# A change to a kernel

A Trainium2 kernel in raw Bass. Each change is traced through the code before it is run; then its result is given, and at the end why.

## The inputs

From the reference program:

~~~python
kernel_name = 'mk_xattn_ffn_d2_seqx_r4_8f97bb'
~~~

The reference program's inputs, by name, type and shape:

~~~text
x: float32 [32, 128, 256]
ctx_1024: float32 [32, 128, 256]
itok_BxS2_0_31: int32 [32, 128]
mask_BxS2_ff1: float32 [32, 128]
L0_xattn_Wq: float32 [256, 256]
L0_xattn_bq: float32 [256]
L0_xattn_Wk: float32 [256, 256]
L0_xattn_bk: float32 [256]
L0_xattn_Wv: float32 [256, 256]
L0_xattn_bv: float32 [256]
L0_xattn_Wo: float32 [256, 256]
L0_xattn_bo: float32 [256]
L0_ffn_router_w: float32 [8, 256]
L0_ffn_w1: float32 [8, 1024, 256]
L0_ffn_w2: float32 [8, 256, 1024]
L0_ffn_expert_scale: float32 [8]
L1_xattn_Wq_c: float32 [256, 256]
L1_xattn_bq_c: float32 [256]
L1_xattn_Wk_s: float32 [256, 256]
L1_xattn_bk_s: float32 [256]
L1_xattn_Wv_s: float32 [256, 256]
L1_xattn_bv_s: float32 [256]
L1_xattn_Wq_s: float32 [256, 256]
L1_xattn_bq_s: float32 [256]
L1_xattn_Wk_c: float32 [256, 256]
L1_xattn_bk_c: float32 [256]
L1_xattn_Wv_c: float32 [256, 256]
L1_xattn_bv_c: float32 [256]
L1_xattn_Wg: float32 [256, 512]
L1_xattn_bg: float32 [256]
L1_ffn_Wg: float32 [256, 8]
L1_ffn_bg: float32 [8]
L1_ffn_W1: float32 [8, 256, 1024]
L1_ffn_W2: float32 [8, 256, 1024]
L1_ffn_W3: float32 [8, 1024, 256]
~~~

## The kernel

This version passes the check below. Parts that the changes do not touch are left out, as marked.

~~~python
from contextlib import ExitStack
import concourse.bass as bass
import concourse.mybir as mybir
ALU = mybir.AluOpType
ACT = mybir.ActivationFunctionType
AX = mybir.AxisListType
F32, F16, I32, U32 = mybir.dt.float32, mybir.dt.float16, mybir.dt.int32, mybir.dt.uint32
P = 128
NB = 32
D = 256
DC = D // P
HEADS, HD = 16, 16
# ... lines 13 to 15 left out
F = 1024
# ... lines 17 to 25 left out
CAP = int(T / E * 1.25)
SPARE1 = E * CAP
CBLK = CAP // P
X_SCALE, W_SCALE, H_SCALE = 64.0, 1024.0, 64.0
M_SCALE = 16.0
# ... lines 31 to 35 left out
def build(nc, a, out):
    with ExitStack() as ctx:
        SHARED, WEIGHTS, WORK = 14 * 1024, E * CH0 * 2 * F * 2, 67424
        map_begin = (nc.sbuf_base + 31) // 32 * 32
        nc.bump_sbuf(SHARED + WEIGHTS + WORK)
        def region(at, size):
            end = [map_begin + at, map_begin + at + size]
            def place(name, shape, dt=F32):
                n = 2 if dt == F16 else 4
                for k in shape[1:]:
                    n *= k
                t = nc.alloc_sbuf_tensor_at(name, shape, dt, offset=end[0])
                end[0] += (n + 31) // 32 * 32
                assert end[0] <= end[1], (name, end)
                return t
            return place
        sb = region(0, SHARED)
        owned = []
        def sem(name):
            s = nc.alloc_semaphore(name=name)
            owned.append(s)
            return s
        psem = sem
# ... lines 59 to 70 left out
        regions = sb("region", [P, 2, E])
# ... lines 72 to 75 left out
        ctxT = sb("ctxT", [P, 2, DC, P])
# ... lines 77 to 79 left out
        psum = ctx.enter_context(nc.psum_tensor("psum", [P, 8, 512], F32))
# ... lines 81 to 95 left out
        s_const = sem("const_loaded")
# ... lines 97 to 103 left out
        def ctx_tile(b):
            t = a["ctxT"][b:b + 1] if isinstance(b, int) else a["ctxT"][bass.ds(b, 1)]
            return t.rearrange("a p c t -> (a p) c t")
# ... lines 107 to 109 left out
        def due(v):
            return not isinstance(v, int) or v > 0
# ... lines 112 to 117 left out
        def load_sems(name):
            return [sem(f"{name}_p{i}") for i in range(2)]
# ... lines 120 to 126 left out
        a_left, a_cleared = sem("a_left"), sem("a_cleared")
        scat = [sem(f"a_scat{i}") for i in range(4)]
        x3_st, row_st = load_sems("x3_st"), sem("row_st")
# ... lines 130 to 136 left out
        f_ld, turn_done, turn_out, col_done, col_out, fold_done, fold_out = sem("f_load"), *(psem(f"f_{n}") for n in (
            "turn", "turno", "col", "colo", "fold", "foldo"))
        kept = len(owned)
        SC = D ** -0.5
        flat = lambda t: t[:, :, :].rearrange("p c d -> p (c d)")
        bqc, bks, bqs, bkc = (score_b[:, i, :] for i in range(len(BN)))
        mc, ms = score_w["Wq_c"], score_w["Wq_s"]
# ... lines 144 to 179 left out
        def fold_act(act):
            act.wait_ge(col_done, 1)
            act.activation(bm[:, :, :].rearrange("p d c -> p (d c)"), psum[:, 2, 0:4], ACT.Copy, scale=SC)
            act.activation(consts[:, :], psum[:, 2, 4:10], ACT.Copy, scale=SC).then_inc(col_out, 1)
# ... lines 184 to 186 left out
        def first_attention():
            work = region(SHARED + WEIGHTS, A_WORK)
            stage = work("stage", [P, 2, F])
            def sa(name, shape, dt=F32):
                return work(name, shape, dt)
            NR, SB = 4, 3
# ... lines 193 to 203 left out
            DIG = 8
            NC = DIG + 3
# ... lines 206 to 236 left out
            kv_const, q_const, a_const = sem("kv_const"), sem("q_const"), sem("a_const")
            made, ident_ready, fill_ready, sel_steps, sel_ready, qb_ready = (psem(n) for n in (
                "made", "ident_ready", "fill_ready", "sel_steps", "sel_ready", "qb_ready"))
            bo_done, bo_ready, code_steps, code_ready, code_st, code_ld = (
                psem("bo_done"), psem("bo_ready"), psem("code_steps"), psem("code_ready"), sem("code_st"), load_sems("code_ld"))
            row_ld, rowf_ready, rowt_done, col_ready = sem("row_ld"), psem("rowf_ready"), psem("rowt_done"), psem("col_ready")
            x_ld, ctx_ld, mask_ld = [sem(f"x_ld{i}") for i in range(4)], load_sems("ctx_ld"), load_sems("mask_ld")
            x1_st, xs_st, stage_ld = load_sems("x1_st"), load_sems("xs_st"), load_sems("stage_ld")
# ... lines 245 to 251 left out
            s_done = [psem(f"s_done{i}") for i in range(NR)]
# ... lines 253 to 255 left out
            pv_done = [psem(f"pv_done{i}") for i in range(4)]
# ... lines 257 to 292 left out
            def nth(b):
                return 16 * (b // 2 + 1)
            def a_sync(sp):
                def load_x(b):
                    if inside(b):
# ... lines 298 to 301 left out
                        sp.dma_start(x8[:, b % 8, :], tile(a["x"], b)).then_inc(x_ld[b % 4], 16)
                def load_ctx(b):
                    if inside(b):
                        if due(b - 1):
                            sp.wait_ge(kv_done, b - 1)
                        sp.dma_start(ctxT[:, b % 2, :, :], ctx_tile(b)).then_inc(ctx_ld[b % 2], 16)
# ... lines 308 to 371 left out
                for p in range(2):
                    sp.wait_ge(x1_st[p], nth(NB - 2 + p))
                    sp.wait_ge(xs_st[p], nth(NB - 2 + p))
# ... lines 375 to 485 left out
            def a_act(act):
# ... lines 487 to 496 left out
                def normalise_x(b):
                    if inside(b):
                        act.wait_ge(n1_rstd, 3 * b + 3)
                        act.wait_ge(x_ld[b % 4], 16 * (b // 4 + 1))
                        if due(b):
                            act.wait_ge(xt_done, b)
                        act.activation(xn[:, :], x8[:, b % 8, :], ACT.Identity, bias=rstd1[:, b % 2, 1:2],
                                       scale=rstd1[:, b % 2, 0:1]).then_inc(xn_ready, 1)
# ... lines 505 to 549 left out
                def expo(b, r):
                    if inside(b):
# ... lines 552 to 554 left out
                        if due(b):
                            for j in range(4):
                                act.wait_ge(pv_done[j], b)
                        act.activation(pT[:, r, :, :].rearrange("p j q -> p (j q)"), psum[:, SB + r, :], ACT.Exp,
                                       bias=amc[:, b:b + 1]).then_inc(exp_done[r], 1)
                def pvT_out(b):
                    if inside(b):
                        for j in range(4):
                            act.wait_ge(pv_done[j], b + 1)
# ... lines 564 to 572 left out
                def high(b):
                    if inside(b):
                        act.wait_ge(stage_ld[b % 2], nth(b))
                        act.activation(piece(arena, b, 0), stage[:, b % 2, :], ACT.Copy, scale=W_SCALE).then_inc(stage_hi, 1)
                def normalise_x1(b):
                    if inside(b):
# ... lines 579 to 581 left out
                        if due(b - 1):
                            act.wait_ge(xs_st[p], nth(b - 2))
                            act.wait_ge(x2t_done, b - 1)
                        act.activation(xn2[:, p, :], xnew[:, p, :], ACT.Identity, bias=rstd2[:, p, 1:2],
                                       scale=rstd2[:, p, 0:1]).then_inc(xn2_ready, 1)
# ... lines 587 to 628 left out
            def a_pe(pe):
# ... lines 630 to 639 left out
                def scores(b):
                    if inside(b):
# ... lines 642 to 649 left out
                        for c in range(DC):
                            for e in range(2):
                                for r in range(NR):
# ... lines 653 to 656 left out
                                    if j == HB - 1:
                                        i.then_inc(s_done[r], 1)
# ... lines 659 to 682 left out
                def values(b):
                    if inside(b):
# ... lines 685 to 687 left out
                        for h in range(HEADS):
# ... lines 689 to 691 left out
                            if t == 3:
                                i.then_inc(pv_done[j], 1)
# ... lines 694 to 727 left out
                def project_kv(b):
                    if inside(b):
                        pe.wait_ge(ctx_ld[b % 2], nth(b))
# ... lines 731 to 744 left out
                        for c in range(DC):
                            i = pe.matmul(psum[:, 1, 256:512], ctxT[:, b % 2, c, :], wv[:, c, :], start=(c == 0), stop=(c == DC - 1))
# ... lines 747 to 827 left out
            def a_dve(dve, tables):
# ... lines 829 to 836 left out
                def stats1(b):
                    if inside(b):
                        dve.wait_ge(x_ld[b % 4], 16 * (b // 4 + 1))
# ... lines 840 to 846 left out
                def residual(b):
                    if inside(b):
# ... lines 849 to 851 left out
                        if due(b - 1):
                            dve.wait_ge(x1_st[p], nth(b - 2))
# ... lines 854 to 871 left out
                def maxima(b):
                    if inside(b):
                        if due(b):
                            dve.wait_ge(m_ready, b)
                        for r in range(NR):
                            dve.wait_ge(s_done[r], b + 1)
# ... lines 878 to 903 left out
                def low(b):
                    if inside(b):
                        dve.wait_ge(stage_hi, b + 1)
                        dve.scalar_tensor_tensor(out=piece(arena, b, 1), in0=stage[:, b % 2, :], scalar=W_SCALE,
# ... lines 908 to 1056 left out
        def first_experts():
            work = region(SHARED + WEIGHTS, STAGED + 41 * 1024)
            stage = work("b_tables", [P, 2, F])
            def sa(name, shape, dt=F32):
                return work("b_" + name, shape, dt)
# ... lines 1062 to 1068 left out
            NX, NT = 6, 4
# ... lines 1070 to 1073 left out
            xT = sa("xT", [P, NT, 2, DC, P], F16)
# ... lines 1075 to 1080 left out
            g_ld, i_ld = [sem(f"b_gather{i}") for i in range(NX)], [sem(f"b_ids{i}") for i in range(NX)]
            xT_ld = [sem(f"b_xT{i}") for i in range(NT)]
            hT_ld, y_st = load_sems("b_hT"), load_sems("b_store")
            hT_high, xT_high = sem("b_hT_high"), sem("b_xT_high")
            xhi_ready, xlo_ready, up_done, silu_done, hi_done, lo_done, down_done, y_ready = (psem(f"b_{n}") for n in (
                "xhi", "xlo", "up", "silu", "hi", "lo", "down", "y"))
            def nth(j, n=2):
                return 16 * (j // n + 1)
            def inside(j):
                return 0 <= j < N_B
            def b_pool(pool, clear, scaled):
                def load_ids(j):
                    if inside(j):
                        if j == FIRST:
                            pool.wait_ge(t_ready, 2)
                        if due(j - NX + 1):
                            pool.wait_ge(g_ld[j % NX], nth(j - NX, NX))
                        pool.indirect_dma_start(gi[:, j % NX, :], None, ids[0], bass.IndirectOffsetOnAxis(ap=ypos[:, j:j + 1], axis=0)
                                                ).then_inc(i_ld[j % NX], 16)
                def gather(j):
                    if inside(j):
# ... lines 1102 to 1104 left out
                        pool.wait_ge(i_ld[j % NX], nth(j, NX))
# ... lines 1106 to 1117 left out
                scaled(pool)
                for p in range(2):
                    pool.wait_ge(y_st[p], nth(N_B - 2 + (N_B + p) % 2))
# ... lines 1121 to 1175 left out
            def b_dve(dve):
                def low_x(j):
                    if inside(j):
                        p = j % NT
                        dve.wait_ge(xhi_ready, j + 1)
                        dve.scalar_tensor_tensor(out=x16[:, p, 1, :], in0=xg[:, j % NX, :], scalar=X_SCALE, in1=x16[:, p, 0, :],
# ... lines 1182 to 1194 left out
            def b_act(act, load_weights):
                def high_x(j):
                    if inside(j):
                        p = j % NT
                        act.wait_ge(g_ld[j % NX], nth(j, NX))
                        if due(j - NT + 1):
                            act.wait_ge(xT_ld[p], nth(j - NT, NT))
                        if j == NT:
                            act.wait_ge(xT_high, 16)
                        act.activation(x16[:, p, 0, :], xg[:, j % NX, :], ACT.Copy, scale=X_SCALE).then_inc(xhi_ready, 1)
                def silu(j):
                    if inside(j):
# ... lines 1207 to 1209 left out
                        for half in range(2):
                            act.wait_ge(up_done, 2 * j + half + 1)
                            act.activation(hid[:, p, half * 512:(half + 1) * 512], psum[:, 1 + 2 * p + half, :], ACT.Silu,
                                           scale=1.0 / (X_SCALE * W_SCALE)).then_inc(silu_done, 1)
                        act.wait_ge(silu_done, 2 * j + 2)
                        if due(j - 1):
                            act.wait_ge(hT_ld[p], nth(j - 2))
                        if j == 2:
                            act.wait_ge(hT_high, 16)
                        act.activation(h16[:, p, 0, :], hid[:, p, :], ACT.Copy, scale=H_SCALE).then_inc(hi_done, 1)
                def y_out(j):
                    if inside(j):
                        p = j % 2
                        act.wait_ge(down_done, j + 1)
                        if due(j - 1):
                            act.wait_ge(y_st[p], nth(j - 2))
                        act.activation(ys[:, p, :], psum[:, 6 + p, 0:D], ACT.Copy, scale=1.0 / (H_SCALE * W_SCALE)).then_inc(y_ready, 1)
                act.activation(hid[:, 0, 0:1], xn2T[:, 0, 0:1], ACT.Silu)
                for j in range(-4, N_B + 2):
# ... lines 1229 to 1231 left out
                    if j >= 14:
                        load_weights(act, j - 14)
            def b_pe(pe):
# ... lines 1235 to 1238 left out
                def up(j):
                    if inside(j):
# ... lines 1241 to 1246 left out
                        else:
                            pe.wait_ge(xT_ld[j % NT], nth(j, NT))
                        if due(j - 1):
                            pe.wait_ge(silu_done, 2 * (j - 1))
                        for half in range(2):
# ... lines 1252 to 1254 left out
                            for n, (px, pw, c) in enumerate(terms):
                                if j == 0 and half == 0 and n == 2 * DC:
                                    pe.wait_ge(xT_ld[0], 16)
                                i = pe.matmul(psum[:, 1 + 2 * p + half, :], xT[:, j % NT, px, c, :], weights(e, c, pw, half * 512, 512),
                                              start=(n == 0), stop=(n == len(terms) - 1))
                            i.then_inc(up_done, 1)
                def down(j):
                    if inside(j):
# ... lines 1263 to 1266 left out
                        else:
                            pe.wait_ge(hT_ld[p], nth(j))
# ... lines 1269 to 1277 left out
                                          start=(n == 0), stop=(n == len(terms) - 1))
                        i.then_inc(down_done, 1)
# ... lines 1280 to 1286 stand in the diff
                        if j == 0:
                            sp.wait_ge(xhi_ready, 1)
                            sp.dma_start_transpose(xT[:, 0, 0, :, :], x16[:, 0, 0, :]).then_inc(xT_high, 16)
                            sp.wait_ge(xlo_ready, 1)
                            sp.dma_start_transpose(xT[:, 0, 1, :, :], x16[:, 0, 1, :]).then_inc(xT_ld[0], 16)
                            return
                        sp.wait_ge(xlo_ready, j + 1)
                        if due(j - NT + 1):
                            sp.wait_ge(up_done, 2 * (j - NT + 1))
                        sp.dma_start_transpose(xT[:, p, :, :, :].rearrange("p h c t -> p (h c) t"),
                                               x16[:, p, :, :].rearrange("p h d -> p (h d)")).then_inc(xT_ld[p], 16)
                def transpose_h(j):
                    if inside(j):
                        p = j % 2
                        if j == 0:
                            sp.wait_ge(hi_done, 1)
                            sp.dma_start_transpose(hT[:, 0, 0, :, :], h16[:, 0, 0, :]).then_inc(hT_high, 16)
                            sp.wait_ge(lo_done, 1)
                            sp.dma_start_transpose(hT[:, 0, 1, :, :], h16[:, 0, 1, :]).then_inc(hT_ld[0], 16)
                            return
                        sp.wait_ge(lo_done, j + 1)
                        if due(j - 1):
                            sp.wait_ge(down_done, j - 1)
                        sp.dma_start_transpose(hT[:, p, :, :, :].rearrange("p h c t -> p (h c) t"),
                                               h16[:, p, :, :].rearrange("p h f -> p (h f)")).then_inc(hT_ld[p], 16)
                def store(j):
                    if inside(j):
                        sp.wait_ge(y_ready, j + 1)
                        sp.dma_start(tile(ys_d, j), ys[:, j % 2, :]).then_inc(y_st[j % 2], 16)
                for j in range(-3, N_B + 2):
                    transpose_h(j)
                    store(j - 2)
# ... lines 1319 to 1324 stand in the diff
        def second_attention():
            early, in_tables = region(SHARED + WEIGHTS + STAGED + 41 * 1024, A_WORK - STAGED - 41 * 1024), region(SHARED + WEIGHTS, STAGED)
            work = region(SHARED, 44 * 1024)
            def sa(name, shape, dt=F32):
                return work("c_" + name, shape, dt)
            def se(name, shape, dt=F32):
                return (in_tables if name in ("wg", "bv", "Wv_high") else early)("c_" + name, shape, dt)
            x6 = se("x6", [P, 6, D])
            wvc, wvs = se("Wv_c", [P, DC, D + 1]), se("Wv_s", [P, DC, D + 1])
            wg = se("wg", [P, 2 * DC, D])
            bg = se("bg", [P, DC])
            bv = se("bv", [P, 2, D + 1])
# ... lines 1337 to 1341 left out
            NY = 4
# ... lines 1343 to 1350 stand in the diff
            pr = sa("pr", [P, 2, P])
            prT = sa("prT", [P, 2, P])
# ... lines 1353 to 1361 left out
            gcum, gat = sa("gcum", [P, RG, E]), sa("gat", [P, RG, E])
# ... lines 1363 to 1369 stand in the diff
            ts_done, tc_done, ts_out, tc_out, vs_done, vc_done, vs_ready, vc_ready = (psem(f"c_{n}") for n in (
                "tsp", "tcp", "tso", "tco", "vsp", "vcp", "vs", "vc"))
            s_done, m_steps, m_ready, e_done, p_steps, p_ready, tp_done, pT_ready = (psem(f"c_{n}") for n in (
                "s", "ms", "m", "e", "ps", "p", "tp", "pT"))
            pv_done, both_ready, gate_done, th_ready, r_steps, r_ready, back_done, x3_ready = (psem(f"c_{n}") for n in (
# ... lines 1375 to 1393 left out
            def nth(b, n=2):
                return 16 * (b // n + 1)
            NL = 7
            def load_weights(eng, i):
                loads_ = [(wvc[:, :, 0:D], a["L1_Wv_c"]), (wvs[:, :, 0:D], a["L1_Wv_s"])]
                loads_ += [(wg[:, :, :], a["L1_Wg"]), (wr[:, :, :], a["L1_router"])]
                loads_ += [(bg[:, :], a["L1_bg"])]
                loads_ += [(bv[:, d, 0:D], a[f"L1_{n}"].partition_broadcast(P)) for d, n in enumerate(("bvc", "bvs"))]
# ... lines 1402 to 1406 left out
            def scaled(pool):
                pool.wait_ge(c_const, 16 * NL)
                pool.wait_ge(col_out, 1)
                for k, wt in enumerate((wvc, wvs)):
                    pool.tensor_copy(wt[:, :, D:D + 1].rearrange("p c a -> p (c a)"), consts[:, 2 * k:2 * k + 2])
                pool.tensor_copy(bv[:, :, D:D + 1].rearrange("p d a -> p (d a)"), consts[:, 4:6])
                pool.tensor_copy(gi[:, :, :], slots[:, :, :])
                pool.tensor_scalar(bg[:, :], bg[:, :], 0.5, None, ALU.mult).then_inc(c_cast, 1)
            def load_x1(sp, b):
                if inside(b):
                    if due(b - 5):
                        sp.wait_ge(x3_ready, b - 5)
# ... lines 1419 to 1432 stand in the diff
                        sp.wait_ge(x3_ready, b + 1)
# ... lines 1434 to 1439 left out
                for b in range(NB + 2):
# ... lines 1441 to 1447 stand in the diff
                    sp.wait_ge(x3_st[p], nth(NB - 2 + p))
                    sp.wait_ge(xs_st[p], nth(NB - 2 + p))
                for p in range(NS):
                    sp.wait_ge(scat[p], scattered(len(GROUPS) - NS + (p - len(GROUPS)) % NS))
            def c_pool(pool):
                bound = pool.to_reg(SPARE1 - 1)
                def gather(b):
                    if inside(b):
                        if b == 0:
                            pool.wait_ge(c_cast, 1)
                        if due(b - NY + 1):
                            pool.wait_ge(x2_ready, b - NY + 1)
                        for k in range(2):
                            pool.indirect_dma_start(yg[:, b % NY, k, :], None, ys_d, bass.IndirectOffsetOnAxis(ap=gi[:, b, k:k + 1], axis=0)
                                                    ).then_inc(yg_ld[b % NY], 16)
# ... lines 1463 to 1514 left out
                for p in range(2):
                    pool.wait_ge(x3_st[p], nth(NB - 2 + p))
                    pool.wait_ge(xs_st[p], nth(NB - 2 + p))
                for p in range(NS):
                    pool.wait_ge(scat[p], scattered(len(GROUPS) - NS + (p - len(GROUPS)) % NS))
            def c_act(act):
# ... lines 1521 to 1524 left out
                def normalise_x(b):
                    if inside(b):
# ... lines 1527 to 1529 left out
                        act.activation(xn[:, :], x6[:, b % 6, :], ACT.Identity, bias=rstd1[:, b % 2, 1:2], scale=rstd1[:, b % 2, 0:1]).then_inc(xn_ready, 1)
                def xnT_out(b):
                    if inside(b):
                        act.wait_ge(xt_done, b + 1)
                        if due(b - 1):
                            act.wait_ge(s_done, b - 1)
# ... lines 1536 to 1554 stand in the diff
                        if due(b):
                            act.wait_ge(p_ready, b)
# ... lines 1557 to 1560 left out
                def pT_out(b):
                    if inside(b):
                        act.wait_ge(tp_done, b + 1)
                        if due(b):
                            act.wait_ge(pv_done, b)
                        act.activation(prT[:, :, :].rearrange("p d k -> p (d k)"), psum[:, 4, 0:2 * P], ACT.Copy).then_inc(pT_ready, 1)
                def both_out(b):
                    if inside(b):
                        act.wait_ge(pv_done, b + 1)
# ... lines 1570 to 1572 left out
                def gate(b):
                    if inside(b):
# ... lines 1575 to 1577 left out
                        for c in range(DC):
                            i = act.activation(th[:, b % 2, c, :], psum[:, 6, c * P:(c + 1) * P], ACT.Tanh, bias=bg[:, c:c + 1], scale=0.5)
                        i.then_inc(th_ready, 1)
                def normalise_x3(b):
                    if inside(b):
                        p = b % 2
                        act.wait_ge(n2_rstd, 3 * b + 3)
                        if due(b - 1):
                            act.wait_ge(xs_st[p], nth(b - 2))
                            act.wait_ge(x2t_done, b - 1)
                        act.activation(xn2[:, p, :], xnew[:, p, :], ACT.Identity, bias=rstd2[:, p, 1:2],
                                       scale=rstd2[:, p, 0:1]).then_inc(xn2_ready, 1)
# ... lines 1590 to 1595 left out
                def second_exp(g):
                    n = GROUPS[g][1]
                    act.wait_ge(d_ready, g + 1)
# ... lines 1599 to 1607 stand in the diff
                for b in range(NB + 3):
# ... lines 1609 to 1615 stand in the diff
                    rows_out(b + 1)
                    pT_out(b)
# ... lines 1618 to 1620 left out
            def c_pe(pe):
# ... lines 1622 to 1624 left out
                def project(wt, src, at):
                    for o in range(DC):
                        for c in range(DC):
                            i = pe.matmul(psum[:, 0, at + o * P:at + (o + 1) * P], wt[:, c, o * P:(o + 1) * P], src[:, c, :],
                                          start=(c == 0), stop=(c == DC - 1))
                    return i
                def project_v(wt, src, bank):
                    for c in range(DC):
                        i = pe.matmul(psum[:, bank, 0:D + 1], src[:, c, :], wt[:, c, :], start=(c == 0), stop=(c == DC - 1))
# ... lines 1634 to 1646 stand in the diff
                        if due(b):
                            pe.wait_ge(xnT_ready, b)
# ... lines 1649 to 1653 left out
                def from_rows(b):
                    if inside(b):
                        p, parts = b % 2, [(c, px, pw) for c in range(DC) for px, pw in ((0, 0), (0, 1), (1, 0))]
                        pe.wait_ge(x_high, b + 1)
                        pe.wait_ge(x_low, b + 1)
                        pe.wait_ge(ts_out, b + 1)
                        for o in range(DC):
                            for k, (c, px, pw) in enumerate(parts):
                                i = pe.matmul(psum[:, 0, D + o * P:D + (o + 1) * P], mcs[:, pw, c, o * P:(o + 1) * P], x16[:, p, px, c, :],
                                              start=(k == 0), stop=(k == len(parts) - 1))
                        i.then_inc(tc_done, 1)
# ... lines 1665 to 1669 left out
                def scores(b):
                    if inside(b):
                        pe.wait_ge(ts_out, b + 1)
                        if due(b):
                            pe.wait_ge(e_done, b)
# ... lines 1675 to 1684 stand in the diff
                        pe.wait_ge(p_ready, b + 1)
                        pe.wait_ge(xnT_ready, min(b + 2, NB))
# ... lines 1687 to 1689 left out
                def values(b):
                    if inside(b):
                        pe.wait_ge(pT_ready, b + 1)
                        pe.wait_ge(vs_ready, b + 1)
                        pe.wait_ge(vc_ready, b + 1)
                        if due(b):
                            pe.wait_ge(both_ready, b)
# ... lines 1697 to 1703 stand in the diff
                        pe.wait_ge(both_ready, b + 1)
                        if due(b):
# ... lines 1706 to 1747 left out
                        i = pe.matmul(psum[:, 7, tot:tot + E], ones16[:, :], ghots16[:, j, :], start=(j == 0), stop=(j == n - 1))
                    i.then_inc(cnt_done, 1)
# ... lines 1750 to 1756 stand in the diff
                for b in range(NB + 3):
# ... lines 1758 to 1764 stand in the diff
                    transpose_p(b)
                    logits(b - 2)
# ... lines 1767 to 1769 left out
            def c_dve(dve):
# ... lines 1771 to 1773 left out
                def add_experts(b):
                    if inside(b):
                        x, rw = x6[:, b % 6, :], routew[:, b, :]
                        dve.wait_ge(yg_ld[b % NY], 2 * nth(b, NY))
                        dve.wait_ge(x_ld[b % 6], nth(b, 6))
                        if due(b - 1):
                            dve.wait_ge(n1_rstd, 3 * (b - 1))
                        dve.scalar_tensor_tensor(out=ytmp[:, :], in0=yg[:, b % NY, 0, :], scalar=rw[:, 0:1], in1=x,
                                                 op0=ALU.mult, op1=ALU.add).then_inc(x2_steps, 1)
                        dve.wait_ge(x2_steps, 2 * b + 1)
                        dve.scalar_tensor_tensor(out=x, in0=yg[:, b % NY, 1, :], scalar=rw[:, 1:2], in1=ytmp[:, :],
# ... lines 1785 to 1787 left out
                        dve.wait_ge(x2_steps, 2 * b + 2)
                        dve.bn_aggr(mv1[:, b % 2, :], st1[:, :]).then_inc(n1_stat, 1)
# ... lines 1790 to 1796 stand in the diff
                        dve.wait_ge(m_steps, 2 * b + 2)
                        dve.tensor_tensor(mneg[:, :], q, mtop[:, :], ALU.subtract).then_inc(m_ready, 1)
# ... lines 1799 to 1822 left out
                def residual(b):
                    if inside(b):
                        p = b % 2
                        dve.wait_ge(back_done, b + 1)
                        if due(b - 1):
                            dve.wait_ge(x3_st[p], nth(b - 2))
# ... lines 1829 to 1835 left out
                        dve.bn_aggr(mv2[:, p, :], st2[:, :]).then_inc(n2_stat, 1)
# ... lines 1837 to 1849 stand in the diff
                        dve.wait_ge(x_high, b + 1)
# ... lines 1851 to 1853 left out
                        dve.scalar_tensor_tensor(out=x16[:, b % 2, 1, :, :], in0=xT[:, b % 2, :, :], scalar=X_SCALE, in1=x16[:, b % 2, 0, :, :],
                                                 op0=ALU.mult, op1=ALU.subtract).then_inc(x_low, 1)
                def split_weights():
                    dve.wait_ge(fold_out, 2)
                    dve.tensor_scalar(mcs[:, 0, :, :], mc[:, :, :], M_SCALE, None, ALU.mult).then_inc(w_split, 1)
                    dve.tensor_scalar(wvh[:, :, :], wvc[:, :, :], W_SCALE, None, ALU.mult).then_inc(w_split, 1)
                    dve.wait_ge(w_split, 2)
                    dve.scalar_tensor_tensor(out=mcs[:, 1, :, :], in0=mc[:, :, :], scalar=M_SCALE, in1=mcs[:, 0, :, :],
                                             op0=ALU.mult, op1=ALU.subtract).then_inc(w_split, 1)
                    dve.wait_ge(w_split, 3)
                    dve.scalar_tensor_tensor(out=wvl, in0=wvc[:, :, :], scalar=W_SCALE, in1=wvh[:, :, :],
# ... lines 1865 to 1892 left out
                def weights_out(g):
# ... lines 1894 to 1899 left out
                    dve.tensor_scalar(gz[:, 0:n], ge[:, 0:n], 1.0, H_SCALE * W_SCALE, ALU.add, ALU.mult).then_inc(w_steps, 1)
# ... lines 1901 to 1915 left out
                def slots_out(g):
# ... lines 1917 to 1930 left out
                    if due(g - NS + 1):
# ... lines 1932 to 1939 stand in the diff
                for b in range(NB + 3):
# ... lines 1941 to 1945 left out
                    if g is not None:
# ... lines 1947 to 1953 stand in the diff
                    top(b - 2)
                    if last_of(b - 2) is not None:
                        hots(last_of(b - 2))
# ... lines 1957 to 1963 stand in the diff
        RING = 4
        assert NQ + CBLK == 8 and PIECES[-1][1] == P
        def second_experts():
            work = region(SHARED + 44 * 1024, WEIGHTS - 44 * 1024)
            def sa(name, shape, dt=F32):
                return work("d_" + name, shape, dt)
# ... lines 1970 to 1972 left out
            xT = sa("xT", [P, 2, 2, DC, CAP], F16)
# ... lines 1974 to 1979 left out
            d_ids, d_idx, w_ld = load_sems("d_ids"), psem("d_idx"), load_sems("d_weights")
            g_ld = [[sem(f"d_gather{p}_{k}") for k in range(CBLK)] for p in range(2)]
            row_ld, d_clear = sem("d_row_load"), psem("d_clear")
# ... lines 1983 to 1997 left out
            def load_weights(sp, u, fc):
# ... lines 1999 to 2002 left out
            def first_weights(sp):
                for u in range(2):
                    load_weights(sp, u, u)
            def d_sync(sp):
# ... lines 2007 to 2009 left out
                def body(e, p):
                    for fc in range(FC):
                        load_weights(sp, e * FC + fc + 4, fc)
                for u in range(2, 4):
                    load_weights(sp, u, u)
# ... lines 2015 to 2055 left out
            def d_pe(pe):
# ... lines 2057 to 2063 left out
                def up(e, p, fc, q):
# ... lines 2065 to 2072 left out
                    for m in range(2):
                        terms = [(c, px, pw) for c in range(DC) for px, pw in ((0, 0), (1, 0), (0, 1))]
                        for k, (c, px, pw) in enumerate(terms):
                            col = (m * DC + c) * P
                            i = pe.matmul(psum[:, q, m * n:(m + 1) * n], w16[:, fc % RING, pw, col:col + P], xT[:, p, px, c, at:at + n],
# ... lines 2078 to 2130 left out
            def d_act(act):
                def high_w(u, fc):
                    if is_unit(u):
# ... lines 2134 to 2136 left out
                        act.activation(w16[:, fc % RING, 0, :], wst[:, fc % 2, :], ACT.Copy, scale=W_SCALE).then_inc(whi, 1)
                def high_x(e, p, k):
                    act.wait_ge(tx_done, CBLK * e + k + 1)
                    act.activation(xT[:, p, 0, :, k * P:(k + 1) * P], turned(e, k).rearrange("p (c t) -> p c t", c=DC),
                                   ACT.Copy, scale=X_SCALE).then_inc(xhi, 1)
                def silu(u, fc, q):
# ... lines 2143 to 2146 left out
                    act.activation(sg[:, fc % 2, at:at + n], psum[:, q, 0:n], ACT.Silu, scale=1.0 / (X_SCALE * W_SCALE)).then_inc(silu_done, 1)
# ... lines 2148 to 2182 left out
            def d_dve(dve):
                def low_w(u, fc):
                    if is_unit(u):
                        dve.wait_ge(whi, u + 1)
                        dve.scalar_tensor_tensor(out=w16[:, fc % RING, 1, :], in0=wst[:, fc % 2, :], scalar=W_SCALE, in1=w16[:, fc % RING, 0, :],
                                                 op0=ALU.mult, op1=ALU.subtract).then_inc(wlo, 1)
                def low_x(e, p, k):
                    dve.wait_ge(xhi, CBLK * e + k + 1)
                    dve.scalar_tensor_tensor(out=xT[:, p, 1, :, k * P:(k + 1) * P],
                                             in0=turned(e, k).rearrange("p (c t) -> p c t", c=DC),
                                             scalar=X_SCALE, in1=xT[:, p, 0, :, k * P:(k + 1) * P],
                                             op0=ALU.mult, op1=ALU.subtract).then_inc(xlo, 1)
                def hidden(u, fc, q):
# ... lines 2196 to 2199 left out
                    dve.scalar_tensor_tensor(out=hf[:, fc % 2, at:at + n], in0=psum[:, q, n:2 * n], scalar=H_SCALE / (X_SCALE * W_SCALE),
# ... lines 2201 to 2253 left out
        a_sync, a_pool, a_act, a_pe, a_dve, a_clear = first_attention()
        a_sems = owned[kept:]
# ... lines 2256 to 2268 stand in the diff
            def _(pool):
                a_pool(pool)
                b_pool(pool, a_clear, c_scaled)
                c_pool(pool)
                d_pool(pool)
            @block.scalar
            def _(act):
                a_act(act)
                fold_act(act)
                b_act(act, c_weights)
                c_act(act)
                d_act(act)
            @block.tensor
            def _(pe):
# ... lines 2283 to 2285 left out
                c_pe(pe)
                d_pe(pe)
            @block.vector
            def _(dve):
                a_dve(dve, tables)
                b_dve(dve)
                c_dve(dve)
                d_dve(dve)
def kernel(**inputs):
# ... lines 2295 to 2310 left out
    arrays = {
        "x": g["x"].reshape(T, D),
        "ctxT": g["ctx_1024"].transpose(0, 2, 1).reshape(NB, DC, P, P).transpose(0, 2, 1, 3),
# ... lines 2314 to 2334 left out
~~~

## The check

Each version is built for the chip and then run in the instruction-level simulator with its race detector on. The run must end, and the outputs must be finite and agree with the reference within bounds. A version can fail by a data race, a semaphore race, a deadlock, NaN or inf, wrong values, a read of memory that it has not written, or a refusal by the build. The simulator fills memory that was never written with NaN and refuses most reads of bytes that still belong to an earlier tile.

## Change 1, to the kernel above

~~~diff
--- before.py
+++ after.py
@@ -1280,7 +1280,7 @@
                 for j in range(-1, N_B + 1):
                     up(j + 1)
                     down(j - 1)
-            def b_sync(sp, first_rows):
+            def b_sync(sp, first_rows, first_ctx):
                 def transpose_x(j):
                     if inside(j):
                         p = j % NT
@@ -1319,6 +1319,7 @@
                     transpose_x(j + 3)
                     if j == N_B - 4:
                         first_rows(sp)
+                first_ctx(sp)
                 for p in range(2):
                     sp.wait_ge(y_st[p], nth(N_B - 2 + (N_B + p) % 2))
             return b_sync, b_pool, b_act, b_pe, b_dve, tables
@@ -1343,8 +1344,14 @@
             yg = sa("yg", [P, NY, 2, D])
             ytmp = sa("ytmp", [P, D])
             xT = sa("xT", [P, 2, DC, P])
-            tcT, tsT = sa("tcT", [P, 2, DC, P]), sa("tsT", [P, 2, DC, P])
-            va = sa("va", [P, 2, 2, D + 1])
+            tcT = sa("tcT", [P, 2, DC, P])
+            CA = 5
+            NC = CA + 1
+            tsT = sa("tsT", [P, NC, DC, P])
+            late = region(SHARED + WEIGHTS - 20480, 20480)
+            more_ctx = late("c_more_ctx", [P, NC - 2, DC, P])
+            ctx_at = [ctxT[:, i, :, :] for i in range(2)] + [more_ctx[:, i, :, :] for i in range(NC - 2)]
+            va = late("c_va", [P, NC, 2, D + 1])
             mtop, mneg = sa("mtop", [P, 2]), sa("mneg", [P, 2])
             ex = sa("ex", [P, 2, P])
             rsum, rinv = sa("rsum", [P, 2]), sa("rinv", [P, 2])
@@ -1363,7 +1370,7 @@
             gslot = sa("gslot", [P, RG * 2])
             gsidx, gsidw = sa("gsidx", [P, NS, RG * 2], U32), sa("gsidw", [P, NS, RG * 2, 2], I32)
             c_const, c_cast = sem("c_const"), psem("c_cast")
-            yg_ld, x_ld, ctx_ld = [sem(f"c_gather{i}") for i in range(NY)], [sem(f"c_row{i}") for i in range(6)], load_sems("c_ctx")
+            yg_ld, x_ld, ctx_ld = [sem(f"c_gather{i}") for i in range(NY)], [sem(f"c_row{i}") for i in range(6)], [sem(f"c_ctx{i}") for i in range(3)]
             xs_st, scat = load_sems("c_xs_st"), [sem(f"c_scat{i}") for i in range(NS)]
             x2_steps, x2_ready, n1_stat, n1_rstd, xn_ready, xt_done, xnT_ready = (psem(f"c_{n}") for n in (
                 "x2s", "x2", "n1stat", "n1rstd", "xn", "xt", "xnT"))
@@ -1419,14 +1426,19 @@
                     sp.dma_start(x6[:, b % 6, :], tile(x1, b)).then_inc(x_ld[b % 6], 16)
             def load_ctx(sp, b):
                 if inside(b):
-                    if due(b - 1):
-                        sp.wait_ge(s_done, b - 1)
-                    sp.dma_start(ctxT[:, b % 2, :, :], ctx_tile(b)).then_inc(ctx_ld[b % 2], 16)
+                    if due(b - CA):
+                        sp.wait_ge(s_done, b - CA)
+                    if due(b - 2):
+                        sp.wait_ge(ctx_ld[b % 3], nth(b - 3, 3))
+                    sp.dma_start(ctx_at[b % NC], ctx_tile(b)).then_inc(ctx_ld[b % 3], 16)
             def first_rows(sp):
                 sp.wait_ge(a_cleared, 1)
                 for b in range(2):
                     load_ctx(sp, b)
                     load_x1(sp, b)
+            def first_ctx(sp):
+                for b in range(2, NC):
+                    load_ctx(sp, b)
             def c_sync(sp, first_weights):
                 def store(b):
                     if inside(b):
@@ -1441,7 +1453,7 @@
                     if b == NB:
                         first_weights(sp)
                     load_x1(sp, b + 3)
-                    load_ctx(sp, b + 2)
+                    load_ctx(sp, b + NC)
                     store_n(b - 2)
                     store(b - 1)
                 for p in range(2):
@@ -1536,19 +1548,19 @@
                             act.wait_ge(vc_done, b - 1)
                         act.activation(x16[:, b % 2, 0, :, :].rearrange("p c t -> p (c t)"), psum[:, 4, D:2 * D], ACT.Copy, scale=X_SCALE).then_inc(x_high, 1)
                         act.activation(xT[:, b % 2, :, :].rearrange("p c t -> p (c t)"), psum[:, 4, D:2 * D], ACT.Copy).then_inc(xnT_ready, 1)
-                def turned_out(b, d, t, done, ready, scale):
+                def turned_out(b, d, t, n, done, ready, scale):
                     if inside(b):
                         act.wait_ge(done, b + 1)
-                        if due(b - 1):
-                            act.wait_ge(s_done, b - 1)
+                        if due(b - n + 1):
+                            act.wait_ge(s_done, b - n + 1)
                         for c in range(DC):
-                            i = act.activation(t[:, b % 2, c, :], psum[:, 0, d * D + c * P:d * D + (c + 1) * P], ACT.Identity,
+                            i = act.activation(t[:, b % n, c, :], psum[:, 0, d * D + c * P:d * D + (c + 1) * P], ACT.Identity,
                                                bias=bm[:, d, c:c + 1], scale=scale)
                         i.then_inc(ready, 1)
                 def ctx_out(b):
-                    turned_out(b, 0, tsT, ts_done, ts_out, SC)
+                    turned_out(b, 0, tsT, NC, ts_done, ts_out, SC)
                 def rows_out(b):
-                    turned_out(b, 1, tcT, tc_done, tc_out, SC / (X_SCALE * M_SCALE))
+                    turned_out(b, 1, tcT, 2, tc_done, tc_out, SC / (X_SCALE * M_SCALE))
                 def expo(b):
                     if inside(b):
                         act.wait_ge(m_ready, b + 1)
@@ -1599,9 +1611,10 @@
                     if due(g):
                         act.wait_ge(w_ready, g)
                     act.activation(ge[:, 0:n], gd[:, 0:n], ACT.Exp).then_inc(ge_ready, 1)
+                for b in range(CA):
+                    ctx_out(b)
                 normalise_x(0)
                 xnT_out(0)
-                ctx_out(0)
                 normalise_x(1)
                 rows_out(0)
                 xnT_out(1)
@@ -1609,7 +1622,7 @@
                     if last_of(b - 3) is not None:
                         second_exp(last_of(b - 3))
                     expo(b)
-                    ctx_out(b + 1)
+                    ctx_out(b + CA)
                     normalise_x3(b - 2)
                     gate(b - 1)
                     x2T_out(b - 2)
@@ -1634,13 +1647,13 @@
                     return i
                 def from_ctx(b):
                     if inside(b):
-                        pe.wait_ge(ctx_ld[b % 2], nth(b))
-                        if due(b):
-                            pe.wait_ge(tc_out, b)
-                        project(ms, ctxT[:, b % 2, :, :], 0).then_inc(ts_done, 1)
+                        pe.wait_ge(ctx_ld[b % 3], nth(b, 3))
+                        if due(b):
+                            pe.wait_ge(ts_out, b)
+                        project(ms, ctx_at[b % NC], 0).then_inc(ts_done, 1)
                         if due(b):
                             pe.wait_ge(vs_ready, b)
-                        project_v(wvs, ctxT[:, b % 2, :, :], 2).then_inc(vs_done, 1)
+                        project_v(wvs, ctx_at[b % NC], 2).then_inc(vs_done, 1)
                 def transpose_x(b):
                     if inside(b):
                         pe.wait_ge(xn_ready, b + 1)
@@ -1675,10 +1688,10 @@
                         if due(b - 2):
                             pe.wait_ge(x2T_ready, b - 2)
                         for c in range(DC):
-                            pe.matmul(psum[:, 3, P:2 * P], tsT[:, b % 2, c, :], xT[:, b % 2, c, :], start=(c == 0), stop=(c == DC - 1))
+                            pe.matmul(psum[:, 3, P:2 * P], tsT[:, b % NC, c, :], xT[:, b % 2, c, :], start=(c == 0), stop=(c == DC - 1))
                         pe.wait_ge(tc_out, b + 1)
                         for c in range(DC):
-                            i = pe.matmul(psum[:, 3, 0:P], tcT[:, b % 2, c, :], ctxT[:, b % 2, c, :], start=(c == 0), stop=(c == DC - 1))
+                            i = pe.matmul(psum[:, 3, 0:P], tcT[:, b % 2, c, :], ctx_at[b % NC][:, c, :], start=(c == 0), stop=(c == DC - 1))
                         i.then_inc(s_done, 1)
                 def transpose_p(b):
                     if inside(b):
@@ -1697,7 +1710,7 @@
                         for d in range(2):
                             for c in range(DC):
                                 at = (d * DC + c) * P
-                                i = pe.matmul(psum[:, 5, at:at + P], va[:, b % 2, 1 - d, c * P:(c + 1) * P], prT[:, d, :], start=True, stop=True)
+                                i = pe.matmul(psum[:, 5, at:at + P], va[:, b % NC, 1 - d, c * P:(c + 1) * P], prT[:, d, :], start=True, stop=True)
                         i.then_inc(pv_done, 1)
                 def gate(b):
                     if inside(b):
@@ -1750,7 +1763,8 @@
                 pe.wait_ge(fold_out, 2)
                 pe.wait_ge(col_out, 1)
                 pe.wait_ge(w_split, 4)
-                from_ctx(0)
+                for b in range(CA):
+                    from_ctx(b)
                 transpose_x(0)
                 from_rows(0)
                 transpose_x(1)
@@ -1758,7 +1772,7 @@
                     scores(b)
                     if last_of(b - 3) is not None:
                         count(last_of(b - 3))
-                    from_ctx(b + 1)
+                    from_ctx(b + CA)
                     gate(b - 1)
                     transpose_x3(b - 2)
                     from_rows(b + 1)
@@ -1790,7 +1804,7 @@
                 def softmax(b):
                     if inside(b):
                         dve.wait_ge(s_done, b + 1)
-                        q = va[:, b % 2, :, D:D + 1].rearrange("p d a -> p (d a)")
+                        q = va[:, b % NC, :, D:D + 1].rearrange("p d a -> p (d a)")
                         dve.tensor_reduce(mtop[:, :], psum[:, 3, 0:2 * P].rearrange("p (d k) -> p d k", d=2), AX.X, ALU.max).then_inc(m_steps, 1)
                         dve.wait_ge(m_steps, 2 * b + 1)
                         dve.tensor_tensor(mtop[:, :], mtop[:, :], q, ALU.add).then_inc(m_steps, 1)
@@ -1837,13 +1851,13 @@
                 def vs_out(b):
                     if inside(b):
                         dve.wait_ge(vs_done, b + 1)
-                        if due(b - 1):
-                            dve.wait_ge(pv_done, b - 1)
-                        dve.tensor_tensor(va[:, b % 2, 1, :], psum[:, 2, 0:D + 1], bv[:, 1, :], ALU.add).then_inc(vs_ready, 1)
+                        if due(b - CA):
+                            dve.wait_ge(pv_done, b - CA)
+                        dve.tensor_tensor(va[:, b % NC, 1, :], psum[:, 2, 0:D + 1], bv[:, 1, :], ALU.add).then_inc(vs_ready, 1)
                 def vc_out(b):
                     if inside(b):
                         dve.wait_ge(vc_done, b + 1)
-                        dve.scalar_tensor_tensor(out=va[:, b % 2, 0, :], in0=psum[:, 1, 0:D + 1], scalar=1.0 / (X_SCALE * W_SCALE), in1=bv[:, 0, :],
+                        dve.scalar_tensor_tensor(out=va[:, b % NC, 0, :], in0=psum[:, 1, 0:D + 1], scalar=1.0 / (X_SCALE * W_SCALE), in1=bv[:, 0, :],
                                                  op0=ALU.mult, op1=ALU.add).then_inc(vc_ready, 1)
                 def low_rows(b):
                     if inside(b):
@@ -1932,8 +1946,10 @@
                         dve.wait_ge(scat[g % NS], scattered(g - NS))
                     dve.tensor_copy(gsidx[:, g % NS, 0:2 * n], gslot[:, 0:2 * n]).then_inc(slot_ready, 1)
                 split_weights()
+                for b in range(CA - 1):
+                    vs_out(b)
                 add_experts(0)
-                vs_out(0)
+                vs_out(CA - 1)
                 add_experts(1)
                 low_rows(0)
                 vc_out(0)
@@ -1947,7 +1963,7 @@
                         weights_out(g)
                         places(g)
                     mix(b - 1)
-                    vs_out(b + 1)
+                    vs_out(b + CA)
                     vc_out(b + 1)
                     if g is not None and last_of(b - 2) is not None:
                         slots_out(g)
@@ -1957,7 +1973,7 @@
                     elif g is not None:
                         slots_out(g)
                     residual(b - 1)
-            return c_sync, c_pool, c_act, c_pe, c_dve, load_weights, scaled, first_rows
+            return c_sync, c_pool, c_act, c_pe, c_dve, load_weights, scaled, first_rows, first_ctx
         PIECES = [(at, min(2 * P, CAP - at)) for at in range(0, CAP, 2 * P)]
         NQ = len(PIECES)
         UW = 2 * DC * P + D
@@ -2256,13 +2272,13 @@
         b_sync, b_pool, b_act, b_pe, b_dve, tables = first_experts()
         for s in a_sems:
             nc.release_semaphore(s)
-        c_sync, c_pool, c_act, c_pe, c_dve, c_weights, c_scaled, c_first_rows = second_attention()
+        c_sync, c_pool, c_act, c_pe, c_dve, c_weights, c_scaled, c_first_rows, c_first_ctx = second_attention()
         d_sync, d_pool, d_act, d_pe, d_dve, d_first_weights = second_experts()
         with nc.Block() as block:
             @block.sync
             def _(sp):
                 a_sync(sp)
-                b_sync(sp, c_first_rows)
+                b_sync(sp, c_first_rows, c_first_ctx)
                 c_sync(sp, d_first_weights)
                 d_sync(sp)
             @block.gpsimd
~~~

### Trace

1. Hunks in order.
 - `b_sync` gains `first_ctx`, called after its loop and before the `y_st` waits.
 - In `second_attention`, `CA = 5` and `NC = 6`. `tsT` grows to 6 slots. `va` (6 slots) and `more_ctx` (4 slots) move to `late`, the last 20480 bytes of the arena. `ctx_at` lists 6 context slots.
 - `ctx_ld` becomes three semaphores.
 - `load_ctx` gets waits for 6 slots, `first_ctx` loads 2..5, and `c_sync` loads `b + NC`.
 - `turned_out` takes the slot count `n`. `ctx_out` uses 6 and `rows_out` uses 2.
 - ACT's prologue runs `ctx_out(0..4)` first, and its loop runs `ctx_out(b + CA)`.
 - PE: `from_ctx` waits on `ts_out` in place of `tc_out`. The prologue runs it for 0..4 and the loop for `b + CA`. `scores` and `values` index by `NC`.
 - DVE: `softmax`, `vs_out` and `vc_out` index by `NC`. The prologue runs `vs_out(0..4)` and the loop `vs_out(b + CA)`.
 - The return tuple and the call pass `first_ctx`.

2. Space. In `late`, `more_ctx` is 4*2*128*4 = 4096 bytes and `va` is 6*2*257*4 = 12336, padded to 12352. The sum is 16448 against 20480. In the 44 KiB `work` region, `tsT` goes from 2048 to 6144 (+4096) and the old `va` of 4112, padded to 4128, leaves. The net is -32 bytes, so the region's assert still holds.

3. Can `more_ctx` be written while phase b still reads expert weights from the arena tail? The last trips of `b_sync` include `store(N_B - 1)`, which waits `y_ready >= N_B`. ACT raises that after `down_done >= N_B`, and PE issues `up` of every block before the last `down`. MATMULs complete in program order. `first_ctx` comes after that store, so the weights are no longer being read. `va` is first written by `vs_out(0)` after `vs_done >= 1`, a matmul of phase c, later still on PE.

4. Phase d places its tensors in `region(SHARED + 44 * 1024, WEIGHTS - 44 * 1024)`, which includes `late`. `first_weights` runs at `b == NB` of `c_sync`. The place of `wst` is in left-out lines, so nothing is concluded from it.

5. Context loads. b=2 waits for nothing. b=3 waits `ctx_ld[0] >= 16`, b=4 `ctx_ld[1] >= 16` and b=5 `ctx_ld[2] >= 16`. b=6 goes to slot 0, waits `s_done >= 1` (scores(0) was the last reader of slot 0) and `ctx_ld[0] >= nth(3,3) = 32`. b=31 waits `s_done >= 26`, which covers scores(25), the previous user of slot 1. Only one load per semaphore is in flight, so intermediate counts cannot be mixed.

6. Slots of `tsT` and `va`. `ctx_out(6)` waits `s_done >= 1`, which covers scores(0). `vs_out(6)` waits `pv_done >= 1`, which covers values(0). At trip b, `vs_out(b + 5)` needs `pv_done >= b`, given at PE's trip b-1. `rows_out` keeps `s_done >= b - 1` with 2 slots. These are sound.

7. Is there a cycle in the prologue? from_ctx(1) needs `ts_out >= 1` and `vs_ready >= 1`. ACT begins with ctx_out(0), and DVE runs vs_out(0) after `split_weights`. from_ctx(4) needs `vs_ready >= 4`, which vs_out(0..3) give before `add_experts(0)`. No cycle shows.

8. PSUM bank 0. `from_ctx` writes columns 0:256 and `from_rows` writes 256:512. ACT reads both halves. The Trainium skill's PSUM page says a TensorE write against a ScalarE read of the same bank and quadrant collides even at disjoint columns, so each PE write must follow every pending ACT read of bank 0.
 from_ctx(b+5) at trip b: scores(b) has already waited `tc_out >= b + 1`, and from_ctx itself waits `ts_out >= b + 5`. All earlier reads are finished, so replacing the `tc_out` wait is harmless.

9. `from_rows` is not changed. It waits `x_high >= b+1`, `x_low >= b+1` and `ts_out >= b+1`. Formerly from_ctx(b) was the latest context projection before from_rows(b), so `ts_out >= b+1` proved its read finished. Now the latest is four blocks further on.
 Prologue: from_rows(0) follows from_ctx(4), with `ts_out >= 1` only. ACT, a strict FIFO, runs ctx_out(0..4) before `xnT_out(0)`, which raises `x_high`. So `x_high >= 1` closes this one.

10. Trip 0. PE issues scores(0), from_ctx(5), gate(-1) and transpose_x3(-2), both empty, then from_rows(1). It waits `x_high >= 2`, `x_low >= 2` and `ts_out >= 2`. `ts_out` is already 5. `x_high` reached 2 in ACT's prologue by xnT_out(1). ACT's trip 0 is expo(0), then ctx_out(5), which reads bank 0 columns 0:256. Does `x_low >= 2` imply that ctx_out(5) has finished? `low_rows(1)` runs on DVE in the loop and waits `x_high`; its lines 1851 to 1853 are left out. After ctx_out(5), ACT's trip 0 has empty calls, `rows_out(1)`, which needs from_rows(1) itself, and `pT_out(0)`, which needs `transpose_p(0)`, later on PE than from_rows(1). If DVE waited for expo(0), that is still before ctx_out(5). DVE's vs_out(5) waits `vs_done`, a PE event. No printed line joins the end of ctx_out(5) to from_rows(1).

11. Are later trips closed? At trip 2, PE's transpose_x3(0) presumably needs `xn2_ready`, raised by ACT's normalise_x3(0) after ctx_out(7), so the gap would close from there on. At trip 1 transpose_x3(-1) is empty, and gate(0) waits `both_ready >= 1`, for a read of values(0) that belongs to trip 0's work. So from_rows(2) against ctx_out(6) also looks open.

12. Can the two meet in time? ctx_out(5) sits behind expo(0), which waits for DVE's maxima of scores(0), while PE goes straight on. from_rows(1) is held only by DVE's `x_low`, so its writes and ACT's two reads fall in the same stretch.

13. Weighing. Slots, loads and space hold on the printed lines. The fault met first is the bank 0 pair in trip 0: `from_rows` kept `ts_out >= b + 1` although `from_ctx` runs five blocks ahead. The expected result is a reported PSUM bank conflict between PE and ACT. The doubt left is a hidden wait in `low_rows` or a tool that reports only actual overlap.

Verdict before the run: it fails with a data race (chance of passing: 14 in 100).

### Result

The version failed with a data race.

~~~text
PsumBankConflict: PSUM bank conflict (core 0): PE WRITE(psum) and the earlier Activation READ(psum) both use PSUM bank 0, partitions 0-31, and nothing orders them: the earlier instruction is Activation instruction #1062 and engine PE is only synchronized with Activation instructions through #1058.
Prior Instruction I-7475 : ACT Activation out=[dt.float32@c_tsT_173_set+1408:[[1536, 128], [1, 128]]] in=[dt.float32@psum_set+128:[[4096, 128], [1, 128]], dt.float32@c_bm_91_set+1:[[4, 128], [1, 1]], 0.0625, 0] func=ActivationFunctionType.Identity  update:S[c_tso]++1
Current Instruction I-27555 :  PE Matmult wait:S[c_tso]>=2 out=[dt.float32@psum_set+256:[[4096, 128], [1, 128]]] in=[dt.float16@c_x16_167_set+512:[[1024, 128], [1, 128]], dt.float16@c_Wk_s_88_set:[[1024, 128], [1, 128]]] start_tensor_calc=True stop_tensor_calc=False tile_size=(128, 128) tile_position=(0, 0) 
~~~

## Trying a fix

Steps 9 and 10 found it: Activation #1062 is the second half of `ctx_out(5)`, whose `tsT` slot is 5, and the matmul is `from_rows(1)` behind `c_tso` >= 2. Its bank 0 guard must count the newest `from_ctx`, already issued, as `b + CA` capped at `NB`.

~~~diff
--- before.py
+++ after.py
@@ -1670,5 +1670,5 @@
                         pe.wait_ge(x_high, b + 1)
                         pe.wait_ge(x_low, b + 1)
-                        pe.wait_ge(ts_out, b + 1)
+                        pe.wait_ge(ts_out, min(b + CA, NB))
                         for o in range(DC):
                             for k, (c, px, pw) in enumerate(parts):
~~~

`from_rows(0)` now waits for 5 reads and `from_rows(1)` for 6, exactly the projections already issued, so bank 0 is quiet at each write. `ctx_out(b + CA)` stands before `rows_out(b + 1)` on ACT and needs only `s_done >= b`, so no cycle appears; the cap covers the last blocks. The scores wait protects only data and stays. The remaining risk is phase d's first weights landing in `late`, since the place of `wst` is not printed. Chance of passing: 80 in 100.

The patched version passed the check.

The run confirms that the raised wait orders the reported pair, in the simulator and not on a chip. It cures the fault and keeps the five-block lead. `from_rows(b + 1)` can no longer overlap `ctx_out(b + CA)`, which the bank requires. The forecast's "needs only `s_done >= b`" is false: that call also has `act.wait_ge(done, b + 1)`, so `ts_done >= b + 6`, and follows `expo(b)`. PE raises `ts_done` before `from_rows(b + 1)`. Parts of the path that releases `expo(b)` are in left-out lines, but the patched run ended, so it met no deadlock.

## Why change 1 failed

The deciding rule is on the Trainium skill's PSUM page: accesses by two engines conflict per bank and 32-partition quadrant, even at disjoint columns. Before change 1, `from_ctx(b + 1)` was the last context projection issued before `from_rows(b + 1)`, so waiting for b + 2 covered its read. On a chip an overlap raises `PSUM_COLLISION` and can corrupt the read. Whether they overlap there was not run.

The trace in hindsight. The forecast before the run was right. Step 10 decided it, with the bank rule of step 8 and the lost meaning of `ts_out >= b+1` from step 9.

The message settles step 10's doubt about `low_rows`: no hidden wait there orders the pair. It also settles the reporting doubt of step 13 in part: the report rests on missing order ("nothing orders them").

Step 11's second pair, from_rows(2) against ctx_out(6), rested partly on left-out lines and was not reported. In the patched version from_rows(2) waits for 2 + 5 = 7, the count after ctx_out(6), so that pair is ordered too. Step 4 left the place of `wst` open; the patched version keeps that part unchanged and passed in the simulator.

To carry over. When one producer into a shared PSUM bank is moved several blocks ahead, recount the waits of every other TensorE writer to that bank, including unedited ones: where they share a 32-partition quadrant, each must be ordered, by its own wait or through another, against the evacuation of the latest block issued, even if the columns are disjoint.
